# Layer 3 and hyperbolic-map scalar chains: early Ln table load on ScalarE, shorter tanh products, dot products interleaved into the atanh steps

A Trainium2 kernel in raw Bass, reviewed for correctness before it was run.

## The reference

~~~python
import numpy as np
import jax
import jax.numpy as jnp
def _softmax(x, axis=-1):
    return jax.nn.softmax(x, axis=axis)
def _gelu(x):
    return jax.nn.gelu(x, approximate=True)
def _silu(x):
    return jax.nn.silu(x)
def _sigmoid(x):
    return jax.nn.sigmoid(x)
def _layernorm(x, axis=-1, eps=1e-05):
    m = jnp.mean(x, axis=axis, keepdims=True)
    v = jnp.var(x, axis=axis, keepdims=True)
    return (x - m) / jnp.sqrt(v + eps)
def _scatter_add(tgt, idx, src, axis=0):
    return tgt.at[idx].add(src)
def _segment_sum(src, seg, n):
    return jax.ops.segment_sum(src, seg, n)
kernel_name = 'mk_adj_preln_d4_adj_r2_c31503'
def setup_inputs(seed: int=0):
    np.random.seed(seed)
    _w = jnp.asarray
    def _rec_inputs():
        import jax
        import jax.numpy as jnp
        _gk = jax.random.key(seed)
        x = -0.000929 + 1 * jax.random.normal(jax.random.fold_in(_gk, 1), (4096, 128), jnp.float32)
        _a = jax.random.bernoulli(jax.random.fold_in(_gk, 2), 0.00195312, (4096, 4096))
        _a = jnp.logical_or(_a, jnp.swapaxes(_a, -1, -2))
        _a = jnp.logical_or(_a, jnp.eye(4096, dtype=bool))
        _af = _a.astype(jnp.float32)
        adj = _af
        return (x, adj)
    x, adj = _rec_inputs()
    def _L0_gnn_setup():
        import jax, jax.numpy as jnp
        import numpy as np
        N, D = (4096, 128)
        EDGE_PROB = 0.005
        COS_EPS = 1e-08
        key = jax.random.key(seed)
        kx, ka = jax.random.split(key)
        x = jax.random.normal(kx, (N, D), dtype=jnp.float32)
        adj = (jax.random.uniform(ka, (N, N)) < EDGE_PROB).astype(jnp.float32)
        return {'t': jnp.float32(0.0), 'x': x, 'adj': adj, 'alpha': jnp.float32(0.5), 'beta': jnp.float32(1.0)}
    _L0_gnn_all = _L0_gnn_setup()
    _L0_gnn_in = {k: v for k, v in _L0_gnn_all.items() if k in ('t', 'alpha', 'beta')}
    del _L0_gnn_all
    def _L1_gnn_setup():
        import jax, jax.numpy as jnp
        import numpy as np
        N = 4096
        F_IN = 128
        F_OUT = 128
        key = jax.random.key(seed)
        k1, k2, k3, k4, k5 = jax.random.split(key, 5)
        x = jax.random.normal(k1, (N, F_IN), dtype=jnp.float32)
        adj = jax.random.uniform(k2, (N, N), dtype=jnp.float32)
        kernel = jax.random.normal(k3, (F_IN, F_OUT), dtype=jnp.float32) * 0.05
        bias = jax.random.normal(k4, (F_OUT,), dtype=jnp.float32) * 0.05
        beta = jax.random.uniform(k5, (N,), dtype=jnp.float32)
        return {'x': x, 'adj': adj, 'kernel': kernel, 'bias': bias, 'beta': beta}
    _L1_gnn_all = _L1_gnn_setup()
    _L1_gnn_in = {k: v for k, v in _L1_gnn_all.items() if k in ('kernel', 'bias', 'beta')}
    del _L1_gnn_all
    def _L2_gnn_setup():
        import jax, jax.numpy as jnp
        import numpy as np
        N = 8192
        C = 128
        F = 128
        key = jax.random.key(seed)
        k1, k2, k3, k4 = jax.random.split(key, 4)
        X = jax.random.normal(k1, (N, C), dtype=jnp.float32)
        adj = jax.random.uniform(k2, (N, N), dtype=jnp.float32)
        W = jax.random.normal(k3, (C, F), dtype=jnp.float32) * 0.05
        b = jax.random.normal(k4, (F,), dtype=jnp.float32) * 0.05
        return {'X': X, 'adj': adj, 'W': W, 'b': b}
    _L2_gnn_all = _L2_gnn_setup()
    _L2_gnn_in = {k: v for k, v in _L2_gnn_all.items() if k in ('W', 'b')}
    del _L2_gnn_all
    def _L3_gnn_setup():
        import jax, jax.numpy as jnp
        import numpy as np
        EPS = 1e-07
        MAX_TANH = 1.0 - 1e-06
        def _norm(v):
            return jnp.maximum(jnp.linalg.norm(v, axis=-1, keepdims=True), EPS)
        def log_map_zero(y):
            n = _norm(y)
            return jnp.arctanh(jnp.clip(n, 0.0, MAX_TANH)) * y / n
        def exp_map_zero(v):
            n = _norm(v)
            return jnp.tanh(n) * v / n
        def h_add(x, y):
            xy = jnp.sum(x * y, axis=-1, keepdims=True)
            x2 = jnp.sum(x * x, axis=-1, keepdims=True)
            y2 = jnp.sum(y * y, axis=-1, keepdims=True)
            num = (1.0 + 2.0 * xy + y2) * x + (1.0 - x2) * y
            den = 1.0 + 2.0 * xy + x2 * y2
            return num / jnp.maximum(den, EPS)
        def h_mul(x, W):
            return exp_map_zero(log_map_zero(x) @ W)
        key = jax.random.key(seed)
        k1, k2, k3, k4 = jax.random.split(key, 4)
        N, F_IN, F_OUT = (4096, 128, 128)
        x = 0.05 * jax.random.normal(k1, (N, F_IN), dtype=jnp.float32)
        a = (jax.random.uniform(k2, (N, N)) < 0.01).astype(jnp.float32)
        adj = a / jnp.maximum(a.sum(axis=1, keepdims=True), 1.0)
        lim_e = np.sqrt(6.0 / (F_IN + F_IN)) * np.sqrt(2.0)
        lim_l = np.sqrt(6.0 / (2 * F_IN + F_OUT)) * np.sqrt(2.0)
        embed = jax.random.uniform(k3, (F_IN, F_IN), minval=-lim_e, maxval=lim_e, dtype=jnp.float32)
        layer = jax.random.uniform(k4, (2 * F_IN, F_OUT), minval=-lim_l, maxval=lim_l, dtype=jnp.float32)
        embed_bias = jnp.zeros((F_IN,), dtype=jnp.float32)
        layer_bias = jnp.zeros((F_OUT,), dtype=jnp.float32)
        return {'x': x, 'adj': adj, 'embed': embed, 'layer': layer, 'embed_bias': embed_bias, 'layer_bias': layer_bias}
    _L3_gnn_all = _L3_gnn_setup()
    _L3_gnn_in = {k: v for k, v in _L3_gnn_all.items() if k in ('embed', 'layer', 'embed_bias', 'layer_bias')}
    del _L3_gnn_all
    return {'x': x, 'adj': adj, 'L0_gnn_t': _L0_gnn_in['t'], 'L0_gnn_alpha': _L0_gnn_in['alpha'], 'L0_gnn_beta': _L0_gnn_in['beta'], 'L1_gnn_kernel': _L1_gnn_in['kernel'], 'L1_gnn_bias': _L1_gnn_in['bias'], 'L1_gnn_beta': _L1_gnn_in['beta'], 'L2_gnn_W': _L2_gnn_in['W'], 'L2_gnn_b': _L2_gnn_in['b'], 'L3_gnn_embed': _L3_gnn_in['embed'], 'L3_gnn_layer': _L3_gnn_in['layer'], 'L3_gnn_embed_bias': _L3_gnn_in['embed_bias'], 'L3_gnn_layer_bias': _L3_gnn_in['layer_bias']}
def reference(x, adj, L0_gnn_t, L0_gnn_alpha, L0_gnn_beta, L1_gnn_kernel, L1_gnn_bias, L1_gnn_beta, L2_gnn_W, L2_gnn_b, L3_gnn_embed, L3_gnn_layer, L3_gnn_embed_bias, L3_gnn_layer_bias):
    import jax
    import jax.numpy as jnp
    def _L0_gnn_ref(t, x, adj, alpha, beta):
        import jax, jax.numpy as jnp
        import numpy as np
        N, D = (4096, 128)
        EDGE_PROB = 0.005
        COS_EPS = 1e-08
        deg = jnp.clip(adj.sum(axis=1), 1.0)
        dis = deg ** (-0.5)
        adj_norm = dis[:, None] * adj * dis[None, :]
        diffusion = adj_norm @ x - x
        norms = jnp.maximum(jnp.linalg.norm(x, axis=-1), COS_EPS)
        sim = x @ x.T / (norms[:, None] * norms[None, :])
        attn = jax.nn.softmax(beta * sim * adj, axis=1)
        attn = jax.lax.stop_gradient(attn)
        return diffusion + jax.nn.sigmoid(alpha) * (attn @ x - x)
    def _L1_gnn_ref(x, adj, kernel, bias, beta):
        import jax, jax.numpy as jnp
        import numpy as np
        N = 4096
        F_IN = 128
        F_OUT = 128
        inv_deg = 1.0 / (jnp.sum(adj, axis=1) + beta)
        agg = adj @ x + beta[:, None] * x
        out = inv_deg[:, None] * agg @ kernel + bias
        return out
    def _L2_gnn_ref(X, adj, W, b):
        import jax, jax.numpy as jnp
        import numpy as np
        N = 8192
        C = 128
        F = 128
        adj_hat = adj + jnp.eye(adj.shape[0], dtype=adj.dtype)
        d_inv_sqrt = 1.0 / jnp.sqrt(jnp.sum(adj_hat, axis=1))
        adj_norm = adj_hat * d_inv_sqrt[:, None] * d_inv_sqrt[None, :]
        out = adj_norm @ (X @ W) + b
        return jax.nn.relu(out)
    def _L3_gnn_ref(x, adj, embed, layer, embed_bias, layer_bias):
        import jax, jax.numpy as jnp
        import numpy as np
        EPS = 1e-07
        MAX_TANH = 1.0 - 1e-06
        def _norm(v):
            return jnp.maximum(jnp.linalg.norm(v, axis=-1, keepdims=True), EPS)
        def log_map_zero(y):
            n = _norm(y)
            return jnp.arctanh(jnp.clip(n, 0.0, MAX_TANH)) * y / n
        def exp_map_zero(v):
            n = _norm(v)
            return jnp.tanh(n) * v / n
        def h_add(x, y):
            xy = jnp.sum(x * y, axis=-1, keepdims=True)
            x2 = jnp.sum(x * x, axis=-1, keepdims=True)
            y2 = jnp.sum(y * y, axis=-1, keepdims=True)
            num = (1.0 + 2.0 * xy + y2) * x + (1.0 - x2) * y
            den = 1.0 + 2.0 * xy + x2 * y2
            return num / jnp.maximum(den, EPS)
        def h_mul(x, W):
            return exp_map_zero(log_map_zero(x) @ W)
        h = h_mul(x, embed)
        h = h_add(h, embed_bias[None, :])
        neigh = exp_map_zero(adj @ log_map_zero(h))
        out = h_mul(jnp.concatenate((x, neigh), axis=1), layer)
        out = h_add(out, layer_bias[None, :])
        return out
    h = jnp.maximum(_layernorm(x, axis=-1), 0.0)
    x = x + _L0_gnn_ref(L0_gnn_t, h, adj, L0_gnn_alpha, L0_gnn_beta)
    h = jnp.maximum(_layernorm(x, axis=-1), 0.0)
    x = x + _L1_gnn_ref(h, adj, L1_gnn_kernel, L1_gnn_bias, L1_gnn_beta)
    h = jnp.maximum(_layernorm(x, axis=-1), 0.0)
    x = x + _L2_gnn_ref(h, adj, L2_gnn_W, L2_gnn_b)
    h = jnp.maximum(_layernorm(x, axis=-1), 0.0)
    x = x + _L3_gnn_ref(h, adj, L3_gnn_embed, L3_gnn_layer, L3_gnn_embed_bias, L3_gnn_layer_bias)
    return x
_drawn_inputs = setup_inputs
def setup_inputs(seed=0):
    import zlib
    import numpy as np
    out = dict(_drawn_inputs(seed))
    spreads = {'L3_gnn_embed_bias': (0.0, 0.8), 'L3_gnn_layer_bias': (0.0, 0.8)}
    factors = {'L1_gnn_beta': 8.0, 'L3_gnn_embed': 3.164}
    for name, (base, spread) in spreads.items():
        noise = np.random.default_rng([zlib.crc32(name.encode()), seed]).standard_normal(out[name].shape)
        drawn = base * np.exp(spread * noise) if base else spread * noise
        out[name] = jnp.asarray(drawn.astype(out[name].dtype))
    for name, factor in factors.items():
        out[name] = (out[name] * factor).astype(out[name].dtype)
    return out
~~~

## The kernel before

This version passed the check below.

Parts that the change does not touch are left out, as marked.

~~~python
from contextlib import ExitStack
import concourse.bass as bass
from concourse import mybir
F32, F16 = mybir.dt.float32, mybir.dt.float16
U8, U16, F8 = mybir.dt.uint8, mybir.dt.uint16, mybir.dt.float8e4
ALU, ACT = mybir.AluOpType, mybir.ActivationFunctionType
N, D = 4096, 128
P = 128
NB = N // P
NP = NB // 2
BC = 4
NCH = NB // BC
CW = BC * P
HALF = N // 2
NG = 4
GB = NB // NG
RING = 4
PAIRS = NP * NCH
BANKS = 3
DUO_BANKS = 9
CAST_AHEAD = 10
EXTRA_CAST_AT = (40, 72)
SLOTS = 4
UNIT = N // 4
TPU = UNIT // 2 // P
UPC = 4 * BC
SUM_AT = [6, 8, 10, 12, 14]
HD_AT = [7, 9, 11, 13, 15]
LOW_AT = [9, 11, 13, 15]
FILL_AT = [27, 28, 29, 30]
TAIL_AT = [1, 2, 4, 5]
DEGREES_AT = {(4, 8): (0, 4), (6, 8): (4, 7), (7, 4): (7, 8)}
ROOT_AT = {(4, 9): 0, (4, 11): 1, (4, 13): 2, (5, 1): 3, (6, 9): 4, (6, 11): 5, (6, 13): 6,
           (7, 5): 7}
H_SCALE = 4096.0
U_SCALE = 16384.0
W_SCALE = 64.0
B_SCALE = 16.0
A_BYTE = 64.0
A_VALUE = 2.0
E_SHIFT = 10.0
LN_EPS, COS_EPS, EPS = 1e-5, 1e-8, 1e-7
MAX_TANH = 1.0 - 1e-6
QUARTERS = ([(0, q) for q in range(7)] + [(1, q) for q in range(7)] + [(0, 7), (1, 7)]
# ... lines 45 to 53 left out
W_AFTER = (W_0, W_1, [15, 20, 29, 35, 46, 51, 61, 67], [24, 26, 33, 35, 42, 49, 57, 64])
T_AFTER = ((), (), [20, 25, 37, 41, 53, 57, 69, 73], ())
V_AFTER = tuple([t + 1 for t in ts] for ts in T_AFTER)
def program(nc, x_in, adj, alpha, beta, l1_kernel, l1_bias, l1_beta, l2_w, l2_b, embed, layer,
            embed_bias, layer_bias, out):
    ctx = ExitStack()
    with ctx:
        def sb(name, shape, dt=F32):
            return ctx.enter_context(nc.sbuf_tensor(name, shape, dt))
        def sem(name):
            return ctx.enter_context(nc.semaphore(name))
        ds = bass.ds
        adj_t = sb("adj_t", [P, NP, N], U16)
        adj_u8 = adj_t[:, :, :].bitcast(U8).rearrange("p c (i t) -> p c i t", t=2)
        adj_f8 = adj_t[:, :, :].bitcast(F8).rearrange("p c (i t) -> p c i t", t=2)
        x = sb("x", [P, NB, D])
        LO, HI = 0, 1
        h_a = sb("h_a", [P, NB, 2, D + 2], F16)
        stage = sb("stage", [P, 2, HALF])
        h_c = stage[:, :, :].rearrange("p a n -> p (a n)").bitcast(F16).rearrange(
            "p (k r f) -> p k r f", r=2, f=D)
        u_t = sb("u_t", [P, 2, N], F16)
        hw = u_t[:, :, :].rearrange("p a n -> p (a n)").bitcast(F32).rearrange(
            "p (k f) -> p k f", f=D)
        beta_t = u_t[:, :, :].rearrange("p a n -> p (a n)").rearrange(
            "p (k r i) -> p k r i", r=2, i=P)
        bytes8 = sb("bytes8", [P, 2, HALF], U8)
        hd_f = bytes8[:, :, :].bitcast(F32)
        beta_sum = bytes8[:, 1, :].bitcast(F32).rearrange("p (b i) -> p b i", i=P)
        ez = sb("ez", [P, RING, CW])
        e_parts = sb("e_parts", [P, 2, RING, CW], F16)
        agg_sb = ez[:, 0, :]
        hf = ez[:, 1, :].rearrange("p (b f) -> p b f", f=D)
        g_f = ez[:, 2:4, :].rearrange("p a (b f) -> p (a b) f", f=D)
        ep = e_parts[:, :, :, :].rearrange("p a r n -> p (a r n)")
        hs = ep[:, 0:2 * CW].rearrange("p (b r f) -> p b r f", r=2, f=D)
        v0 = ep[:, 2 * CW:6 * CW].bitcast(F32).rearrange("p (b f) -> p b f", f=D)
        act_junk = ep[:, 6 * CW:8 * CW].bitcast(F32).rearrange("p (b f) -> p b f", f=D)
        tmp = bytes8[:, 0, :].bitcast(F32).rearrange("p (b f) -> p b f", f=D)
        ht = bytes8[:, 1, :].bitcast(F16).rearrange("p (b r i) -> p b r i", b=BC, r=2)
        h0f = adj_t[:, :, (NCH - 1) * CW:].bitcast(F32).rearrange("p c (t f) -> p c t f", t=2)
        u0f = adj_t[:, :, 5 * CW:6 * CW].bitcast(F32).rearrange("p c (t f) -> p c t f", t=2)
        att_sb = sb("att_sb", [P, BC, D + 1])
        kernel_sb = sb("kernel_sb", [D, D])
        w_sb = sb("w_sb", [D, D])
        embed_top = sb("embed_top", [D, 2, D])
        layer_bot_sb = sb("layer_bot_sb", [D, D])
        layer_bot = layer_bot_sb[:, :]
        ident32_sb = sb("ident32_sb", [P, P])
        ident32 = ident32_sb[:, :]
        ident16 = sb("ident16", [P, P], F16)
        ident16x2 = sb("ident16x2", [P, P], F16)
        bias_bc = sb("bias_bc", [P, 4, D])
        l1_bias_bc, l2_b_bc, eb_bc, lb_bc = (bias_bc[:, n, :] for n in range(4))
        scal = sb("scal", [P, 12])
        (alpha_c, beta_c, e_alpha, sig_c, sig_h, x_coef, beta_s, shift_c, y2_embed, y2_layer,
         neg_half, half) = (scal[:, n:n + 1] for n in range(12))
        deg_parts = sb("deg_parts", [P, NB, 4])
        cols = sb("cols", [P, 10, NB])
        (deg, dis, inv_deg, beta2, d2, l1b, rs0, nb0, sq_h, norm0) = (
            cols[:, n, :] for n in range(10))
        st = sb("st", [P, GB, 6])
        mv = sb("mv", [P, BC, 2])
        mv0 = sb("mv0", [P, NB, 2])
        small = sb("small", [P, 4, BC])
        rec, ve, rs, nb = (small[:, n, :] for n in range(4))
        PB = 2 * BC
        hyp = att_sb[:, :, :].rearrange("p b f -> p (b f)")[:, 0:26 * PB].rearrange(
            "p (n b) -> p n b", b=PB)
        (n_h, l_h, v_sq, n_v, v_y, a_c, b_c, at_n, at_o, at_t, at_u, at_l, at_w, th_q, th,
         th_a, th_x, x2, a_sq, n_a, n_h2, cat_sq, n_cat, tq, h2_sq, r_a) = (
            hyp[:, n, :] for n in range(26))
        embed16 = att_sb[:, :, :].rearrange("p b f -> p (b f)")[:, 26 * PB:26 * PB + 2 * D].bitcast(
            F16).rearrange("p (r a f) -> p r a f", r=2, a=2)
        ps_s = ctx.enter_context(nc.psum_tensor("ps_s", [P, 4, CW], F32))
        ps_acc = ctx.enter_context(nc.psum_tensor("ps_acc", [P, 2, CW], F32))
        ps_t = ctx.enter_context(nc.psum_tensor("ps_t", [P, 2, CW], F32))
        score_banks = (ps_s[:, 0:2, :], ps_s[:, 2:4, :], ps_t[:, :, :])
        def bank_of(p):
            return p % 2 if p < DUO_BANKS else p % BANKS
        stage4 = stage[:, :, :].rearrange("p a (b n) -> p (a b) n", b=2)
        bytes4 = bytes8[:, :, :].rearrange("p a (b n) -> p (a b) n", b=2)
        def unit_of(n):
            return n // UPC * BC + n % BC, n % UPC // BC
        att_acc = ps_acc[:, :, :].rearrange("p k (b f) -> p (k b) f", b=2)
        w_out = ps_s[:, 0, :].rearrange("p (b f) -> p b f", f=D)
        w_out2 = ps_s[:, :, :].rearrange("p (a r) (b f) -> p a r b f", r=2, f=D)
        prep_out2 = ps_s[:, 2:4, :].rearrange("p a (b r f) -> p (a b) r f", b=2, r=2)
        names = ("params_in stored cast_done ident_ok sig_e col_ok stats_ok "
# ... lines 143 to 146 left out
                 "h_sq_in n_h_ok v_sq_in n_v_ok h2_sq_in n_h2_ok a_sq_in n_a_ok cat_sq_in "
                 "n_cat_ok tanh_in tanh_out ln_in ln_out h2_ok v_ok v_out split_g loop_in loop_out beta_split beta_in "
                 "x_less x_att").split()
        adj_in = [sem(f"adj_in{n}") for n in range(SLOTS)]
        adj_turned = [sem(f"adj_turned{n}") for n in range(SLOTS)]
        x_loaded = [sem(f"x_loaded{n}") for n in range(NG)]
        (params_in, stored, cast_done, ident_ok, sig_e, col_ok, stats_ok,
# ... lines 154 to 157 left out
         h_sq_in, n_h_ok, v_sq_in, n_v_ok, h2_sq_in, n_h2_ok, a_sq_in, n_a_ok, cat_sq_in,
         n_cat_ok, tanh_in, tanh_out, ln_in, ln_out, h2_ok, v_ok, v_out, split_g, loop_in, loop_out,
         beta_split,
         beta_in, x_less, x_att) = (
# ... lines 162 to 165 left out
        N_PARAMS = 12
        def parts_of(buf):
            return h_c if buf else h_a[:, :, :, 0:D]
        PAIR = slice(0, PB)
        def part_cut(pars):
            return slice(BC * pars[0], BC * (pars[-1] + 1))
        def hd_of(m):
            return hd_f[:, m % 2, :].rearrange("p (b f) -> p b f", f=D)
# ... lines 174 to 215 left out
        def _(pool):
# ... lines 217 to 221 left out
            for m, v in ((ident16[:, :], 1.0), (ident16x2[:, :], A_VALUE), (ident32, 1.0)):
                g.affine_select(out=m, in_=m, compare_op=ALU.not_equal, fill=v, base=0,
                                pattern=[[-1, P]], channel_multiplier=1).then_inc(ident_ok, 1)
            g.memset(neg_half, -0.5).then_inc(ident_ok, 1)
            g.memset(half, 0.5).then_inc(ident_ok, 1)
            g.memset(h_a[:, :, LO, D:D + 2], 0.0).then_inc(ident_ok, 1)
            g.memset(h_a[:, :, HI, D:D + 2], 1.0).then_inc(ident_ok, 1)
# ... lines 229 to 231 left out
            def rstd0(n):
                pool.wait_ge(stats_ok, n + 1)
                power(rs0[:, GB * n:GB * (n + 1)], neg_half).then_inc(rstd_ok, 1)
            def norm_u(n):
                pool.wait_ge(sq_ok, n + 1)
                power(norm0[:, GB * n:GB * (n + 1)], neg_half).then_inc(norm_ok, 1)
            def high_h(q):
                pool.wait_ge(relu_ok, q + 1)
# ... lines 240 to 254 left out
            def root_degree(c):
                pool.wait_ge(pow_in, 1 if c < 4 else 2 if c < 7 else 3)
                power(dis[:, BC * c:BC * (c + 1)], neg_half).then_inc(pow_ok, 1)
            rstd0(0)
            rstd0(1)
# ... lines 260 to 290 left out
            pool.wait_ge(pow_in, 4)
            power(d2, neg_half).then_inc(pow_ok, 1)
            def rstd(at):
                pool.wait_ge(l_stats, at + 1)
                power(ve, neg_half).then_inc(l_rstd, 1)
            def root(src, dst, ready, done, count):
                pool.wait_ge(ready, count)
                g.tensor_tensor(dst, src, half.broadcast_to(dst.shape), ALU.pow).then_inc(done, 1)
            def of_chunk(cols, par):
                return cols[:, BC * par:BC * (par + 1)]
# ... lines 301 to 337 left out
            roots_of_pair(NCH // 2 - 1)
            def roots_of_part(i, pars, k):
                for par in pars:
                    root(of_chunk(a_sq, par), of_chunk(n_a, par), a_sq_in, n_a_ok,
                         2 * i + par + 1)
                cut = part_cut(pars)
                root(cat_sq[:, cut], n_cat[:, cut], cat_sq_in, n_cat_ok, k + 1)
                for par in pars:
                    root_v(NCH + 2 * i + par, par)
            with pool.Fori(0, NCH // 2 - 2) as i:
# ... lines 348 to 351 left out
        def _(act):
            a = nc.scalar
            one = lambda v: v.rearrange("(a n) -> a n", a=1).broadcast_to([P, v.shape[0]])
            for dst, src in ((alpha_c, one(alpha)), (beta_c, one(beta)),
                             (kernel_sb[:, :], l1_kernel), (w_sb[:, :], l2_w),
                             (embed_top[:, 0, :], embed), (embed_top[:, 1, :], layer[0:D, :]),
                             (layer_bot, layer[D:2 * D, :]),
                             (l1_bias_bc, one(l1_bias)), (l2_b_bc, one(l2_b)),
                             (eb_bc, one(embed_bias)), (lb_bc, one(layer_bias))):
                act.dma_start(dst, src).then_inc(params_in, 16)
            act.dma_start(l1b.rearrange("p (c t) -> p c t", t=2),
                          l1_beta.rearrange("(c p t) -> p c t", p=P, t=2)).then_inc(params_in, 16)
            def cast_unit(n):
# ... lines 365 to 368 left out
                a.activation(bytes4[:, n % SLOTS, :], stage4[:, n % SLOTS, :], ACT.Copy,
                             scale=A_BYTE, accum_out=deg_parts[:, rows, cq:cq + 1]
                             ).then_inc(cast_done, 1)
            def relu_quarter(q):
# ... lines 373 to 486 left out
            with act.Fori(0, NCH // 2) as i:
                for par in range(2):
                    relu_chunk(2 * i + par, NCH + 2 * i + par)
            def squares(src, dst, scale=1.0, ready=None, count=0):
                act.drain()
                if ready is not None:
                    act.wait_ge(ready, count)
                for b in range(BC):
                    last = a.activation(act_junk[:, b, :], src(b), ACT.Square, scale=scale,
                                        accum_out=dst(b))
                return last
            def squares_h(m):
                squares(lambda b: hf[:, b, :], lambda b: sq_h[:, ds(BC * m + b, 1)],
                        scale=1.0 / H_SCALE).then_inc(h_sq_in, 1)
            def prep_evac(m, par):
                act.wait_ge(prep_done, m + 1)
                back = 1.0 / (H_SCALE * W_SCALE)
                a.activation(v0[:, BC * par:BC * (par + 1), :], prep_out2[:, :, 0, :], ACT.Copy,
                             scale=back).then_inc(v_out, 1)
                squares(lambda b: prep_out2[:, b, 0, :],
                        lambda b: v_sq[:, BC * par + b:BC * par + b + 1],
                        scale=back).then_inc(v_sq_in, 1)
                a.activation(hw[:, ds(BC * m, BC), :], prep_out2[:, :, 1, :], ACT.Copy,
                             scale=back).then_inc(hw_out, 1)
            def ln_step(k, cut=PAIR):
                act.wait_ge(ln_in, k)
                a.activation(at_l[:, cut], at_u[:, cut], ACT.Ln).then_inc(ln_out, 1)
            def tanh_step(k, src, cut=PAIR):
                act.wait_ge(tanh_in, k)
                a.activation(th[:, cut], src, ACT.Tanh).then_inc(tanh_out, 1)
            def squares_h2(i):
                for par in range(2):
                    squares(lambda b: g_f[:, BC * par + b, :],
                            lambda b: h2_sq[:, BC * par + b:BC * par + b + 1],
                            ready=h2_ok, count=2 * i + par + 1
                            ).then_inc(h2_sq_in, 1)
            agg_evac(2 * NCH, ps_acc[:, 0, :])
# ... lines 524 to 534 left out
                prep_evac(m - 1, 1)
                tanh_step(i + 1, n_v)
                agg_evac(2 * NCH + m, ps_acc[:, 0, :])
                squares_h2(i)
                ln_step(2 * i + 2)
                agg_evac(2 * NCH + m + 1, ps_acc[:, 1, :])
                relu_chunk(m, 2 * NCH + m)
                squares_h(m)
                ht_evac(m)
                relu_chunk(m + 1, 2 * NCH + m + 1)
                squares_h(m + 1)
                prep_evac(m, 0)
            i = NCH // 2 - 1
            ht_evac(NCH - 1)
            ln_step(2 * i + 1)
            prep_evac(NCH - 1, 1)
            tanh_step(i + 1, n_v)
            squares_h2(i)
            ln_step(2 * i + 2)
            def layer3_part(i, pars, k):
                banks = (ps_acc[:, 0, :], ps_acc[:, 1, :], ps_t[:, 1, :], ps_t[:, 0, :])
                for par in pars:
                    agg_evac(3 * NCH + 2 * i + par, banks[(2 * i + par) % 4])
                    squares(lambda b: w_out2[:, par, 1, b, :],
                            lambda b: a_sq[:, BC * par + b:BC * par + b + 1],
                            ready=agg_turned, count=2 * i + par + 1
                            ).then_inc(a_sq_in, 1)
                cut = part_cut(pars)
                tanh_step(NCH // 2 + 2 * k + 1, n_a[:, cut], cut)
                for par in pars:
                    squares(lambda b: v0[:, BC * par + b, :],
                            lambda b: v_sq[:, BC * par + b:BC * par + b + 1],
                            ready=v_ok, count=2 * i + par + 1
                            ).then_inc(v_sq_in, 1)
                ln_step(NCH + k + 1, cut)
                tanh_step(NCH // 2 + 2 * k + 2, n_v[:, cut], cut)
            for i in range(NCH // 2 - 2):
                layer3_part(i, (0, 1), i)
            for n in range(4):
                layer3_part(NCH // 2 - 2 + n // 2, (n % 2,), NCH // 2 - 2 + n)
        @block.vector
        def _(dve):
            v = nc.vector
            def stats0(n):
                dve.wait_ge(x_loaded[n], 16)
                for k in range(GB):
                    v.bn_stats(st[:, k, :], x[:, GB * n + k, :])
                dve.drain()
                for k in range(GB):
                    v.bn_aggr(mv0[:, GB * n + k, :], st[:, k, :])
                dve.drain()
                v.tensor_scalar(rs0[:, GB * n:GB * (n + 1)], mv0[:, GB * n:GB * (n + 1), 1],
                                LN_EPS, None, ALU.add).then_inc(stats_ok, 1)
            def scale0(n):
                g = slice(GB * n, GB * (n + 1))
                dve.wait_ge(rstd_ok, n + 1)
                v.scalar_tensor_tensor(nb0[:, g], mv0[:, g, 0], -H_SCALE, rs0[:, g], ALU.mult,
                                       ALU.mult).then_inc(scale_ok, 1)
                v.tensor_scalar(rs0[:, g], rs0[:, g], H_SCALE, None, ALU.mult
                                ).then_inc(scale_ok, 1)
            def square_h(q):
                dve.wait_ge(relu_ok, q + 1)
                for b in range(BC):
                    k = BC * q + b
                    h = h0f[:, k // 2, k % 2, :]
                    v.scalar_tensor_tensor(u0f[:, k // 2, k % 2, :], h,
                                           1.0 / (H_SCALE * H_SCALE), h, ALU.mult,
                                           ALU.mult, accum_out=sq_h[:, k:k + 1])
            def norm0_in(n):
                g = slice(GB * n, GB * (n + 1))
# ... lines 605 to 622 left out
            def beta_columns():
                dve.wait_ge(params_in, 16 * N_PARAMS)
                v.tensor_scalar(beta_s, beta_c, 1.0 / (U_SCALE * U_SCALE * A_BYTE), None, ALU.mult
                                ).then_inc(col_ok, 1)
                v.tensor_scalar(shift_c, beta_c, 0.0, -1.0, ALU.max, ALU.mult)
                dve.drain()
                v.tensor_scalar(shift_c, shift_c, E_SHIFT, None, ALU.add).then_inc(col_ok, 1)
            def gate_columns():
                dve.wait_ge(sig_e, 1)
                v.tensor_scalar(sig_c, e_alpha, 1.0, None, ALU.add)
                dve.drain()
                v.reciprocal(sig_c, sig_c)
                dve.drain()
                v.tensor_scalar(sig_h, sig_c, 1.0 / H_SCALE, None, ALU.mult)
                v.tensor_scalar(x_coef, sig_c, 1.0, -1.0 / H_SCALE, ALU.add, ALU.mult)
                dve.drain()
# ... lines 639 to 653 left out
            def att_evac(c):
# ... lines 655 to 657 left out
                v.reciprocal(rec, att_acc[:, :, D]).then_inc(acc_free, 1)
                v.tensor_scalar(att_sb[:, :, 0:D], att_acc[:, :, 0:D], sig_h, None, ALU.mult
                                ).then_inc(acc_free, 1)
            def att_tail(c, b):
# ... lines 662 to 774 left out
            dve.drain()
            for n, (y, y2) in enumerate(((eb_bc, y2_embed), (lb_bc, y2_layer))):
                v.scalar_tensor_tensor(g_f[:, n, :], y, 1.0, y, ALU.mult, ALU.mult, accum_out=y2)
            v.tensor_scalar(embed16[:, HI, :, :], embed_top[:, :, :], W_SCALE, None, ALU.mult)
            v.tensor_scalar(beta2, l1b, B_SCALE / H_SCALE, None, ALU.mult)
            dve.drain()
            v.scalar_tensor_tensor(embed16[:, LO, :, :], embed_top[:, :, :], W_SCALE,
# ... lines 782 to 787 left out
            dve.drain()
            v.tensor_scalar(inv_deg, inv_deg, 1.0 / B_SCALE, None, ALU.mult)
            dve.drain()
            def update_x(col, src, m):
# ... lines 792 to 796 left out
            def norm_stats(m):
# ... lines 798 to 803 left out
                dve.drain()
                v.tensor_scalar(ve, mv[:, :, 1], LN_EPS, None, ALU.add).then_inc(l_stats, 1)
            def norm_scale(L, m):
                dve.wait_ge(l_rstd, NCH * L + m + 1)
# ... lines 808 to 810 left out
                else:
                    v.tensor_scalar(rs, ve, H_SCALE, None, ALU.mult)
                dve.drain()
                v.scalar_tensor_tensor(nb, mv[:, :, 0], -1.0, rs, ALU.mult, ALU.mult
# ... lines 815 to 825 left out
            def layer0_step(m, first=False):
# ... lines 827 to 832 left out
                v.tensor_copy(hm[:, :, HI, :], hf)
                v.tensor_tensor(tmp, hf, beta2[:, ds(BC * m, BC)].unsqueeze(2)
                                .broadcast_to([P, BC, D]), ALU.mult)
                dve.drain()
                v.tensor_tensor(hm[:, :, LO, :], hf, hm[:, :, HI, :], ALU.subtract
                                ).then_inc(l_split, 1)
                if not first:
                    dve.wait_ge(beta_in, 32 * m)
                split(hs, tmp, beta_split)
            layer0_step(0, True)
            with dve.Fori(0, NCH - 1) as i:
                layer0_step(i + 1)
            def beta_add(m, bank):
                kb = ds(BC * m, BC)
                v.tensor_tensor(beta_sum, beta_t[:, kb, HI, :], beta_t[:, kb, LO, :], ALU.add)
                dve.drain()
                dve.wait_ge(agg_done, NCH + m + 1)
                v.scalar_tensor_tensor(agg_sb, bank, B_SCALE / (H_SCALE * A_VALUE),
                                       beta_sum.rearrange("p b i -> p (b i)"), ALU.mult, ALU.add
                                       ).then_inc(agg_out, 1)
            def layer1_step(m, par):
                beta_add(m, ps_acc[:, par, :])
                dve.wait_ge(w_done, NCH + m + 2)
                dve.wait_ge(bias_in, m + 1)
                update_x(inv_deg, w_out, m)
                norm_stats(m)
                norm_scale(1, m)
                split_h(1, m)
            dve.wait_ge(beta_in, 32 * NCH)
            with dve.Fori(0, NCH // 2) as i:
                for par in range(2):
                    layer1_step(2 * i + par, par)
            def atanh_begin(n, factor, cut=PAIR):
                v.tensor_scalar(at_n[:, cut], n[:, cut], EPS, MAX_TANH, ALU.max, ALU.min)
                v.tensor_scalar(n[:, cut], n[:, cut], EPS, None, ALU.max)
                dve.drain()
                v.tensor_scalar(at_o[:, cut], at_n[:, cut], -1.0, 1.0, ALU.mult, ALU.add)
                dve.drain()
                v.reciprocal(at_o[:, cut], at_o[:, cut])
                dve.drain()
                v.scalar_tensor_tensor(at_t[:, cut], at_n[:, cut], 2.0, at_o[:, cut], ALU.mult,
                                       ALU.mult)
                dve.drain()
                v.tensor_scalar(at_u[:, cut], at_t[:, cut], 1.0, None, ALU.add).then_inc(ln_in, 1)
                dve.drain()
                v.scalar_tensor_tensor(at_w[:, cut], at_u[:, cut], -1.0, n[:, cut], ALU.add,
                                       ALU.mult)
                dve.drain()
                v.reciprocal(at_w[:, cut], at_w[:, cut])
                dve.drain()
                v.scalar_tensor_tensor(at_w[:, cut], at_t[:, cut], 0.5 * factor, at_w[:, cut],
                                       ALU.mult, ALU.mult)
                dve.drain()
            def atanh_end(dst, k, cut=PAIR):
                dve.wait_ge(ln_out, k)
                v.tensor_tensor(dst[:, cut], at_l[:, cut], at_w[:, cut], ALU.mult)
                dve.drain()
            def dot_with(y, ready, count, pars=(0, 1)):
                for par in pars:
                    dve.wait_ge(ready, count + par + 1)
                    for b in range(BC * par, BC * (par + 1)):
                        v.scalar_tensor_tensor(tmp[:, b % BC, :], v0[:, b, :], 1.0, y,
                                               ALU.mult, ALU.mult, accum_out=v_y[:, b:b + 1])
                    dve.drain()
            def exp_map_add(scale, y2, at, k_tanh, pars=(0, 1)):
                cut = part_cut(pars)
                dve.wait_ge(n_v_ok, at + pars[-1] + 1)
                v.tensor_tensor(n_v[:, cut], n_v[:, cut], scale[:, cut], ALU.mult)
                dve.drain()
                v.tensor_scalar(n_v[:, cut], n_v[:, cut], EPS, None, ALU.max).then_inc(tanh_in, 1)
                dve.drain()
                v.reciprocal(th_q[:, cut], n_v[:, cut])
                dve.drain()
                v.tensor_tensor(th_q[:, cut], th_q[:, cut], scale[:, cut], ALU.mult)
                dve.drain()
                v.scalar_tensor_tensor(th_a[:, cut], v_y[:, cut], 2.0, th_q[:, cut], ALU.mult,
                                       ALU.mult)
                v.tensor_tensor(th_x[:, cut], v_sq[:, cut], th_q[:, cut], ALU.mult)
                dve.drain()
                v.tensor_tensor(th_x[:, cut], th_x[:, cut], th_q[:, cut], ALU.mult)
                dve.drain()
                dve.wait_ge(tanh_out, k_tanh)
                v.tensor_tensor(th_q[:, cut], th_q[:, cut], th[:, cut], ALU.mult)
                v.tensor_tensor(th_a[:, cut], th_a[:, cut], th[:, cut], ALU.mult)
                v.tensor_tensor(th_x[:, cut], th_x[:, cut], th[:, cut], ALU.mult)
                dve.drain()
                v.tensor_tensor(x2[:, cut], th_x[:, cut], th[:, cut], ALU.mult)
                v.tensor_scalar(a_c[:, cut], th_a[:, cut], 1.0, None, ALU.add)
                dve.drain()
                v.scalar_tensor_tensor(b_c[:, cut], x2[:, cut], y2, a_c[:, cut], ALU.mult, ALU.add)
                v.scalar_tensor_tensor(th_q[:, cut], a_c[:, cut], y2, th_q[:, cut], ALU.add,
                                       ALU.mult)
                v.tensor_scalar(x2[:, cut], x2[:, cut], -1.0, 1.0, ALU.mult, ALU.add)
                dve.drain()
                v.tensor_scalar(b_c[:, cut], b_c[:, cut], EPS, None, ALU.max)
                dve.drain()
                v.reciprocal(b_c[:, cut], b_c[:, cut])
                dve.drain()
                v.tensor_tensor(a_c[:, cut], th_q[:, cut], b_c[:, cut], ALU.mult)
                v.tensor_tensor(b_c[:, cut], b_c[:, cut], x2[:, cut], ALU.mult)
                dve.drain()
            def layer2_x(m):
                dve.wait_ge(w_done, 2 * NCH + m + 2)
                for b in range(BC):
                    v.scalar_tensor_tensor(tmp[:, b, :], w_out[:, b, :],
                                           d2[:, ds(BC * m + b, 1)], l2_b_bc, ALU.mult, ALU.add)
                dve.drain()
                xc = x[:, ds(BC * m, BC), :]
                v.scalar_tensor_tensor(xc, tmp, 0.0, xc, ALU.max, ALU.add)
                dve.drain()
                norm_stats(m)
            def embed_begin(i):
                dve.wait_ge(n_h_ok, 2 * i + 2)
                atanh_begin(n_h, 1.0)
                atanh_end(l_h, 2 * i + 1)
                dot_with(eb_bc, v_out, 2 * i)
                exp_map_add(l_h, y2_embed, 2 * i, i + 1)
                for b in range(PB):
                    v.tensor_scalar(g_f[:, b, :], eb_bc, b_c[:, b:b + 1], None, ALU.mult)
                dve.drain()
                for b in range(PB):
                    last = v.scalar_tensor_tensor(g_f[:, b, :], v0[:, b, :], a_c[:, b:b + 1],
                                                  g_f[:, b, :], ALU.mult, ALU.add)
                    if b % BC == BC - 1:
                        last.then_inc(h2_ok, 1)
            def log_begin(i):
                dve.wait_ge(n_h2_ok, 2 * i + 2)
                atanh_begin(n_h2, H_SCALE)
            def log_end(i, par):
                cut = slice(BC * par, BC * (par + 1))
# ... lines 963 to 968 left out
                norm_scale(2, m)
                split_h(2, m)
            with dve.Fori(0, NCH // 2 - 1) as i:
                m = 2 * i + 2
                embed_begin(i)
                layer2_x(m)
                log_begin(i)
                norm_scale(2, m)
                atanh_end(l_h, 2 * i + 2)
                split_h(2, m)
                layer2_x(m + 1)
                log_end(i, 0)
                norm_scale(2, m + 1)
                log_end(i, 1)
                split_h(2, m + 1)
            embed_begin(NCH // 2 - 1)
            log_begin(NCH // 2 - 1)
            atanh_end(l_h, NCH)
            log_end(NCH // 2 - 1, 0)
            log_end(NCH // 2 - 1, 1)
            def layer3_part(i, pars, k):
                cut = part_cut(pars)
                blocks = range(BC * pars[0], BC * (pars[-1] + 1))
                dve.wait_ge(n_a_ok, 2 * i + pars[-1] + 1)
                v.tensor_scalar(n_a[:, cut], n_a[:, cut], EPS, None, ALU.max
                                ).then_inc(tanh_in, 1)
                dve.drain()
                v.reciprocal(r_a[:, cut], n_a[:, cut])
                dve.drain()
                v.tensor_tensor(cat_sq[:, cut], r_a[:, cut], r_a[:, cut], ALU.mult)
                dve.drain()
                v.tensor_tensor(cat_sq[:, cut], cat_sq[:, cut], a_sq[:, cut], ALU.mult)
                dve.drain()
                dve.wait_ge(tanh_out, NCH // 2 + 2 * k + 1)
                v.tensor_tensor(tq[:, cut], th[:, cut], r_a[:, cut], ALU.mult)
                v.tensor_tensor(cat_sq[:, cut], cat_sq[:, cut], th[:, cut], ALU.mult)
                dve.drain()
                v.tensor_tensor(cat_sq[:, cut], cat_sq[:, cut], th[:, cut], ALU.mult)
                dve.drain()
                v.tensor_tensor(cat_sq[:, cut], cat_sq[:, cut],
                                sq_h[:, ds(PB * i + cut.start, len(blocks))], ALU.add
                                ).then_inc(cat_sq_in, 1)
                dve.wait_ge(w_done, 3 * NCH + 2 * i + pars[-1] + 2)
                for b in blocks:
                    last = v.scalar_tensor_tensor(v0[:, b, :], w_out2[:, b // BC, 0, b % BC, :],
                                                  tq[:, b:b + 1],
                                                  hw[:, ds(PB * i + b, 1), :]
                                                  .rearrange("p a f -> p (a f)"),
                                                  ALU.mult, ALU.add)
                    if b % BC == BC - 1:
                        last.then_inc(v_ok, 1)
                dve.drain()
                dve.wait_ge(n_cat_ok, k + 1)
                atanh_begin(n_cat, 1.0, cut)
                dot_with(lb_bc, v_ok, 2 * i, pars)
                atanh_end(l_h, NCH + k + 1, cut)
                exp_map_add(l_h, y2_layer, NCH + 2 * i, NCH // 2 + 2 * k + 2, pars)
                for par in pars:
                    for b in range(BC * par, BC * (par + 1)):
                        xb = x[:, ds(PB * i + b, 1), :].rearrange("p a f -> p (a f)")
                        v.scalar_tensor_tensor(xb, lb_bc, b_c[:, b:b + 1], xb, ALU.mult, ALU.add)
                    dve.drain()
                    for b in range(BC * par, BC * (par + 1)):
                        xb = x[:, ds(PB * i + b, 1), :].rearrange("p a f -> p (a f)")
                        last = v.scalar_tensor_tensor(xb, v0[:, b, :], a_c[:, b:b + 1], xb,
                                                      ALU.mult, ALU.add)
                    last.then_inc(x_done, 1)
            with dve.Fori(0, NCH // 2 - 2) as i:
                layer3_part(i, (0, 1), i)
            for n in range(4):
                layer3_part(NCH // 2 - 2 + n // 2, (n % 2,), NCH // 2 - 2 + n)
        @block.tensor
        def _(pe):
            t = nc.tensor
            pe.wait_ge(ident_ok, 10)
            def turn_u(q):
                pe.wait_ge(u_ok, q + 1)
                if q >= 2:
                    pe.wait_ge(ut_ok, q - 1)
                for k in range(BC * q, BC * (q + 1)):
                    last = t.transpose(ps_t[:, q % 2, P * (k % BC):P * (k % BC + 1)],
                                       u0f[:, k // 2, k % 2, :], ident32)
                last.then_inc(ut_ps, 1)
            def scores(p):
# ... lines 1053 to 1112 left out
            def aggregate(L, c, q):
# ... lines 1114 to 1134 left out
                if c < (4 if L == 3 else 2):
                    ready, n = ((hd_ok, 0), (l_split, 1), (l_split, NCH + 1), (split_g, 0))[L]
                    pe.wait_ge(ready, n + q + 1)
                if L >= 2 and q == c:
                    pe.wait_ge((loop_in, loop_out)[L - 2], c + 1)
# ... lines 1140 to 1155 left out
            def weights(L, m):
# ... lines 1157 to 1168 left out
                else:
# ... lines 1170 to 1173 left out
                    else:
                        pe.wait_ge(v_ok, m - 1)
                    for b in range(BC):
                        last = t.transpose(w_out2[:, m % 2, 1, b, :],
# ... lines 1178 to 1213 left out
_INS = ["x", "adj", "L0_gnn_alpha", "L0_gnn_beta", "L1_gnn_kernel", "L1_gnn_bias", "L1_gnn_beta",
        "L2_gnn_W", "L2_gnn_b", "L3_gnn_embed", "L3_gnn_layer", "L3_gnn_embed_bias",
        "L3_gnn_layer_bias"]
def kernel(**inputs):
# ... lines 1218 to 1222 left out
    for n in _INS:
# ... lines 1224 to 1226 left out
        args.append(nc.dram_tensor(f"in_{n}", v.shape, mybir.dt.from_np(v.dtype),
                                   kind="ExternalInput").ap())
    out = nc.dram_tensor("out_0", (N, D), F32, kind="ExternalOutput").ap()
# ... lines 1230 to 1233 left out
~~~

## The change

The change shortens the serial VectorE chain in the layer 3 tail and in the shared exponential-map helper. The tanh factor is folded into `th_q` and `tq` once, so the later products need fewer instructions and drains. The bias dot products run in the gaps before the drains of `atanh_begin`. A throwaway `Ln` on ScalarE brings the table in before the real `ln_step` needs it.

~~~diff
--- before.py
+++ after.py
@@ -104,11 +104,11 @@
         ident16 = sb("ident16", [P, P], F16)
         ident16x2 = sb("ident16x2", [P, P], F16)
         bias_bc = sb("bias_bc", [P, 4, D])
         l1_bias_bc, l2_b_bc, eb_bc, lb_bc = (bias_bc[:, n, :] for n in range(4))
-        scal = sb("scal", [P, 12])
+        scal = sb("scal", [P, 13])
         (alpha_c, beta_c, e_alpha, sig_c, sig_h, x_coef, beta_s, shift_c, y2_embed, y2_layer,
-         neg_half, half) = (scal[:, n:n + 1] for n in range(12))
+         neg_half, half, ln_first) = (scal[:, n:n + 1] for n in range(13))
         deg_parts = sb("deg_parts", [P, NB, 4])
         cols = sb("cols", [P, 10, NB])
         (deg, dis, inv_deg, beta2, d2, l1b, rs0, nb0, sq_h, norm0) = (
             cols[:, n, :] for n in range(10))
@@ -560,8 +560,9 @@
                             ready=agg_turned, count=2 * i + par + 1
                             ).then_inc(a_sq_in, 1)
                 cut = part_cut(pars)
                 tanh_step(NCH // 2 + 2 * k + 1, n_a[:, cut], cut)
+                a.activation(ln_first, half, ACT.Ln)
                 for par in pars:
                     squares(lambda b: v0[:, BC * par + b, :],
                             lambda b: v_sq[:, BC * par + b:BC * par + b + 1],
                             ready=v_ok, count=2 * i + par + 1
@@ -861,9 +862,9 @@
             dve.wait_ge(beta_in, 32 * NCH)
             with dve.Fori(0, NCH // 2) as i:
                 for par in range(2):
                     layer1_step(2 * i + par, par)
-            def atanh_begin(n, factor, cut=PAIR):
+            def atanh_begin(n, factor, cut=PAIR, between=lambda step: None):
                 v.tensor_scalar(at_n[:, cut], n[:, cut], EPS, MAX_TANH, ALU.max, ALU.min)
                 v.tensor_scalar(n[:, cut], n[:, cut], EPS, None, ALU.max)
                 dve.drain()
                 v.tensor_scalar(at_o[:, cut], at_n[:, cut], -1.0, 1.0, ALU.mult, ALU.add)
@@ -873,27 +874,33 @@
                 v.scalar_tensor_tensor(at_t[:, cut], at_n[:, cut], 2.0, at_o[:, cut], ALU.mult,
                                        ALU.mult)
                 dve.drain()
                 v.tensor_scalar(at_u[:, cut], at_t[:, cut], 1.0, None, ALU.add).then_inc(ln_in, 1)
+                between(0)
                 dve.drain()
                 v.scalar_tensor_tensor(at_w[:, cut], at_u[:, cut], -1.0, n[:, cut], ALU.add,
                                        ALU.mult)
+                between(1)
                 dve.drain()
                 v.reciprocal(at_w[:, cut], at_w[:, cut])
+                between(2)
                 dve.drain()
                 v.scalar_tensor_tensor(at_w[:, cut], at_t[:, cut], 0.5 * factor, at_w[:, cut],
                                        ALU.mult, ALU.mult)
+                between(3)
                 dve.drain()
             def atanh_end(dst, k, cut=PAIR):
                 dve.wait_ge(ln_out, k)
                 v.tensor_tensor(dst[:, cut], at_l[:, cut], at_w[:, cut], ALU.mult)
                 dve.drain()
-            def dot_with(y, ready, count, pars=(0, 1)):
-                for par in pars:
+            def dot(y, b):
+                v.scalar_tensor_tensor(tmp[:, b % BC, :], v0[:, b, :], 1.0, y, ALU.mult, ALU.mult,
+                                       accum_out=v_y[:, b:b + 1])
+            def dot_with(y, ready, count):
+                for par in (0, 1):
                     dve.wait_ge(ready, count + par + 1)
                     for b in range(BC * par, BC * (par + 1)):
-                        v.scalar_tensor_tensor(tmp[:, b % BC, :], v0[:, b, :], 1.0, y,
-                                               ALU.mult, ALU.mult, accum_out=v_y[:, b:b + 1])
+                        dot(y, b)
                     dve.drain()
             def exp_map_add(scale, y2, at, k_tanh, pars=(0, 1)):
                 cut = part_cut(pars)
                 dve.wait_ge(n_v_ok, at + pars[-1] + 1)
@@ -904,21 +911,17 @@
                 v.reciprocal(th_q[:, cut], n_v[:, cut])
                 dve.drain()
                 v.tensor_tensor(th_q[:, cut], th_q[:, cut], scale[:, cut], ALU.mult)
                 dve.drain()
+                dve.wait_ge(tanh_out, k_tanh)
+                v.tensor_tensor(th_q[:, cut], th_q[:, cut], th[:, cut], ALU.mult)
+                dve.drain()
                 v.scalar_tensor_tensor(th_a[:, cut], v_y[:, cut], 2.0, th_q[:, cut], ALU.mult,
                                        ALU.mult)
                 v.tensor_tensor(th_x[:, cut], v_sq[:, cut], th_q[:, cut], ALU.mult)
                 dve.drain()
-                v.tensor_tensor(th_x[:, cut], th_x[:, cut], th_q[:, cut], ALU.mult)
-                dve.drain()
-                dve.wait_ge(tanh_out, k_tanh)
-                v.tensor_tensor(th_q[:, cut], th_q[:, cut], th[:, cut], ALU.mult)
-                v.tensor_tensor(th_a[:, cut], th_a[:, cut], th[:, cut], ALU.mult)
-                v.tensor_tensor(th_x[:, cut], th_x[:, cut], th[:, cut], ALU.mult)
-                dve.drain()
-                v.tensor_tensor(x2[:, cut], th_x[:, cut], th[:, cut], ALU.mult)
                 v.tensor_scalar(a_c[:, cut], th_a[:, cut], 1.0, None, ALU.add)
+                v.tensor_tensor(x2[:, cut], th_x[:, cut], th_q[:, cut], ALU.mult)
                 dve.drain()
                 v.scalar_tensor_tensor(b_c[:, cut], x2[:, cut], y2, a_c[:, cut], ALU.mult, ALU.add)
                 v.scalar_tensor_tensor(th_q[:, cut], a_c[:, cut], y2, th_q[:, cut], ALU.add,
                                        ALU.mult)
@@ -994,17 +997,14 @@
                                 ).then_inc(tanh_in, 1)
                 dve.drain()
                 v.reciprocal(r_a[:, cut], n_a[:, cut])
                 dve.drain()
-                v.tensor_tensor(cat_sq[:, cut], r_a[:, cut], r_a[:, cut], ALU.mult)
-                dve.drain()
-                v.tensor_tensor(cat_sq[:, cut], cat_sq[:, cut], a_sq[:, cut], ALU.mult)
-                dve.drain()
                 dve.wait_ge(tanh_out, NCH // 2 + 2 * k + 1)
                 v.tensor_tensor(tq[:, cut], th[:, cut], r_a[:, cut], ALU.mult)
-                v.tensor_tensor(cat_sq[:, cut], cat_sq[:, cut], th[:, cut], ALU.mult)
-                dve.drain()
-                v.tensor_tensor(cat_sq[:, cut], cat_sq[:, cut], th[:, cut], ALU.mult)
+                dve.drain()
+                v.tensor_tensor(cat_sq[:, cut], tq[:, cut], a_sq[:, cut], ALU.mult)
+                dve.drain()
+                v.tensor_tensor(cat_sq[:, cut], cat_sq[:, cut], tq[:, cut], ALU.mult)
                 dve.drain()
                 v.tensor_tensor(cat_sq[:, cut], cat_sq[:, cut],
                                 sq_h[:, ds(PB * i + cut.start, len(blocks))], ALU.add
                                 ).then_inc(cat_sq_in, 1)
@@ -1018,10 +1018,13 @@
                     if b % BC == BC - 1:
                         last.then_inc(v_ok, 1)
                 dve.drain()
                 dve.wait_ge(n_cat_ok, k + 1)
-                atanh_begin(n_cat, 1.0, cut)
-                dot_with(lb_bc, v_ok, 2 * i, pars)
+                dve.wait_ge(v_ok, 2 * i + pars[-1] + 1)
+                def dots(step):
+                    for par in pars:
+                        dot(lb_bc, BC * par + step)
+                atanh_begin(n_cat, 1.0, cut, dots)
                 atanh_end(l_h, NCH + k + 1, cut)
                 exp_map_add(l_h, y2_layer, NCH + 2 * i, NCH // 2 + 2 * k + 2, pars)
                 for par in pars:
                     for b in range(BC * par, BC * (par + 1)):
~~~

## The check

The check is the build for the chip, then a run in the instruction-level simulator with its race detector on. The run must end, and the outputs must be finite and agree with the reference within bounds. The ways it can end:

A. it passes
B. a data race: two accesses to the same memory (SBUF, PSUM or DRAM) that nothing orders, a PSUM bank conflict among them
C. a semaphore race: a wait that different increments can meet, or an increment or clear that is not ordered with a wait and can change what the wait sees
D. deadlock or hang: instructions wait on each other for ever, whether the build finds the cycle, the simulator stops, or the run times out
E. NaN or inf turns up in an output or on the way
F. wrong values: finite, but they differ from the reference by more than the check allows
G. a read of memory that was never written or still holds another tile's data, or an access out of bounds
H. the build refuses the kernel: no space, an operand or instruction that the hardware rules do not allow, or a check of the builder such as low-precision accumulation
I. the chip stops the program with an error

## The review, before the run

**Algebra of `exp_map_add`.** The old code built `th_x = v_sq*q*q*th`, then `x2 = th_x*th`. The new code sets `q' = q*th`, `th_a = 2*v_y*q'`, `th_x = v_sq*q'` and `x2 = th_x*q'`. The values are the same up to rounding. Each read of `th_q`, `th_x` or `th_a` follows a `dve.drain()`. `th` is read only after `dve.wait_ge(tanh_out, k_tanh)`. The wait moves earlier, but `tanh_in` is still incremented before it and only VectorE-local work is skipped, so no cycle appears.

**`cat_sq`.** `tq*a_sq*tq` equals the old `r_a²*a_sq*th²`. The read of `a_sq` now falls after the tanh wait. ScalarE rewrites `a_sq` in a later part only after its `squares` on `v0` waits on `v_ok`. VectorE raises `v_ok` after the `cat_sq` chain, so this write-after-read is ordered.

**Reuse of `th`.** ScalarE overwrites `th` only after another `tanh_in`, which VectorE issues after its last read. Safe.

**Counts.** `v_ok` rises once per par. The new wait `2 * i + pars[-1] + 1` gives 2 and 4 in the two pair trips. It gives 5, 6, 7, 8 in the four single parts. `ln_in`, `tanh_in`, `cat_sq_in` and `x_done` keep their counts.

**The dummy `Ln`.** `a.activation(ln_first, half, ACT.Ln)` computes ln(0.5), which is finite. `half` is written once on Pool under `ident_ok`. TensorE waits for `ident_ok` at 10, and ScalarE later waits on TensorE, so the read is ordered. Successive writes of `ln_first` are separated by the `act.drain()` that opens `squares`. `scal` grows by 4 bytes per partition. The visible tensors total about 227,400 of 229,376 bytes, so space is tight but moves very little.

**Shapes and indices.** The four `between` calls give steps 0 to 3, so `BC * par + step` covers every block once. `v_y` columns are distinct and are consumed in `exp_map_add` several drains later. `dot_with` loses `pars`, and the visible remaining caller uses both pars. The closure runs at once, so `pars` is bound correctly.

**Least trusted place: `tmp` inside `dots`.** `dot` writes its elementwise result to `tmp[:, b % BC, :]`. In the loop `dve.Fori(0, NCH // 2 - 2)`, `pars` is `(0, 1)`. Step 0 therefore issues `dot(lb_bc, 0)` and then `dot(lb_bc, 4)`, and both write `tmp[:, 0, :]`. Steps 1, 2 and 3 do the same with slots 1, 2 and 3.

Nothing stands between the two writes. The drain comes only after `between(step)` returns, and neither dot carries a semaphore. The old `dot_with` ran par 0 over four distinct slots, drained, then ran par 1. That inner drain was not needed for `v_y`, which is read much later; its visible effect was to separate the two uses of `tmp`.

The rest of the kernel follows the same discipline:
- `act_junk` has one slot per block, and `squares` drains before reusing it.
- `square_h` discards into a separate block of `u0f` each time.
- The bias norms discard into `g_f[:, n, :]`.

No visible code rewrites the same bytes on one engine without a drain or a wait. Write-after-read without a drain is common where the second instruction updates the same view in place, as with `n` in `atanh_begin`, so that form is evidently accepted. Write-after-write has no such precedent.

The values are harmless, since `tmp` is discarded here and only `accum_out` matters. The Trainium skill's VectorE page says its drain is a start-to-start gap and not a data-visibility fence, with a semaphore needed for same-engine read-after-write. A detector that holds a write as pending until a drain or wait would report the second dot. A detector that trusts in-order writes on one engine would accept it, and then the change passes. The four single-par tail parts do not repeat a slot.

Chances: A 38%, B 53%, C 2%, D 2%, E 1%, F 1%, G 1%, H 2%, I 0%.

Forecast: B

## The result

The version failed with a data race.

~~~text
RaceCondition: Single-core race (core 0)
WRITE(bytes8) without proper synchronization with prior op WRITE(bytes8) which is DVE instruction #1347, but this WRITE is only synchronized with DVE instructions through #1345.
Prior Instruction I-5090 : DVE TensorScalarPtr out=[dt.float32@bytes8_set:[[1024, 128], [1, 128]], dt.float32@att_sb_set+32:[[516, 128], [1, 1]]] in=[dt.float32@e_parts_set+512:[[2048, 128], [1, 128]], 1, dt.float32@bias_bc_set+384:[[512, 128], [1, 128]]] op0=AluOpType.mult reverse0=False op1=AluOpType.mult reverse1=False apply_transpose=False is_tensor_scalar_addr=False is_scalar_tensor_tensor=True is_tensor_tensor_scan=False negate_second_output=False 
Current Instruction I-5091 : DVE TensorScalarPtr out=[dt.float32@bytes8_set:[[1024, 128], [1, 128]], dt.float32@att_sb_set+36:[[516, 128], [1, 1]]] in=[dt.float32@e_parts_set+1024:[[2048, 128], [1, 128]], 1, dt.float32@bias_bc_set+384:[[512, 128], [1, 128]]] op0=AluOpType.mult reverse0=False op1=AluOpType.mult reverse1=False apply_transpose=False is_tensor_scalar_addr=False is_scalar_tensor_tensor=True is_tensor_tensor_scan=False negate_second_output=False 
~~~

## The repair

A later version passed the same check. Against the failing version:

~~~diff
--- before.py
+++ after.py
@@ -886,26 +886,26 @@
                 dve.drain()
                 v.scalar_tensor_tensor(at_w[:, cut], at_t[:, cut], 0.5 * factor, at_w[:, cut],
                                        ALU.mult, ALU.mult)
                 between(3)
                 dve.drain()
             def atanh_end(dst, k, cut=PAIR):
                 dve.wait_ge(ln_out, k)
                 v.tensor_tensor(dst[:, cut], at_l[:, cut], at_w[:, cut], ALU.mult)
                 dve.drain()
-            def dot(y, b):
-                v.scalar_tensor_tensor(tmp[:, b % BC, :], v0[:, b, :], 1.0, y, ALU.mult, ALU.mult,
+            def dot(y, b, spare):
+                v.scalar_tensor_tensor(spare, v0[:, b, :], 1.0, y, ALU.mult, ALU.mult,
                                        accum_out=v_y[:, b:b + 1])
             def dot_with(y, ready, count):
                 for par in (0, 1):
                     dve.wait_ge(ready, count + par + 1)
                     for b in range(BC * par, BC * (par + 1)):
-                        dot(y, b)
+                        dot(y, b, tmp[:, b % BC, :])
                     dve.drain()
             def exp_map_add(scale, y2, at, k_tanh, pars=(0, 1)):
                 cut = part_cut(pars)
                 dve.wait_ge(n_v_ok, at + pars[-1] + 1)
                 v.tensor_tensor(n_v[:, cut], n_v[:, cut], scale[:, cut], ALU.mult)
                 dve.drain()
                 v.tensor_scalar(n_v[:, cut], n_v[:, cut], EPS, None, ALU.max).then_inc(tanh_in, 1)
                 dve.drain()
                 v.reciprocal(th_q[:, cut], n_v[:, cut])
@@ -1016,19 +1016,19 @@
                                                   .rearrange("p a f -> p (a f)"),
                                                   ALU.mult, ALU.add)
                     if b % BC == BC - 1:
                         last.then_inc(v_ok, 1)
                 dve.drain()
                 dve.wait_ge(n_cat_ok, k + 1)
                 dve.wait_ge(v_ok, 2 * i + pars[-1] + 1)
                 def dots(step):
                     for par in pars:
-                        dot(lb_bc, BC * par + step)
+                        dot(lb_bc, BC * par + step, g_f[:, BC * par + step, :])
                 atanh_begin(n_cat, 1.0, cut, dots)
                 atanh_end(l_h, NCH + k + 1, cut)
                 exp_map_add(l_h, y2_layer, NCH + 2 * i, NCH // 2 + 2 * k + 2, pars)
                 for par in pars:
                     for b in range(BC * par, BC * (par + 1)):
                         xb = x[:, ds(PB * i + b, 1), :].rearrange("p a f -> p (a f)")
                         v.scalar_tensor_tensor(xb, lb_bc, b_c[:, b:b + 1], xb, ALU.mult, ALU.add)
                     dve.drain()
                     for b in range(BC * par, BC * (par + 1)):
~~~

## Why

The fault is in the new `dots` closure together with the new `dot`. `dot` discards its elementwise product into `tmp[:, b % BC, :]`, and `dots(step)` calls it once for each par:

`for par in pars:`
`    dot(lb_bc, BC * par + step)`

In the paired body, `dve.Fori(0, NCH // 2 - 2)` with `pars` equal to `(0, 1)`, step 0 calls it with b = 0 and then b = 4. Since BC is 4, `b % BC` is 0 both times, so both instructions write the same 128 floats of `tmp`. No drain, wait or other instruction stands between them. The drain in `atanh_begin` comes only after `between(0)` has returned.

The tool text names exactly this pair:
- Both outputs are `bytes8_set:[[1024, 128], [1, 128]]` at offset 0. `tmp` is the first row of `bytes8` viewed as float32, so this is slot 0.
- The accumulator outputs are `att_sb_set+32` and `att_sb_set+36`. `v_y` is column group 4 of `hyp` with PB = 8, so block 0 sits at 4·8 + 0 = 32 and block 4 at 36.
- The inputs are `e_parts_set+512` and `e_parts_set+1024`. `v0` starts at 2·CW halves, which is 512 floats, and block 4 lies 4·128 floats further on.
- `bias_bc_set+384` is `lb_bc`, the fourth row of 128.

The prior write is DVE instruction #1347, and the current one is synchronized only through #1345. The last drain before the pair stands ahead of the `at_u` instruction, so it covers neither `at_u` nor the first dot. That agrees with the numbers, although the message does not print #1346.

The version before wrote the same `tmp` slots for both pars and passed. Its `dot_with` ran four distinct slots, drained, and only then ran the other par. The change kept the slot formula `b % BC` but reordered the calls by step, which put the two users of one slot side by side.

Steps 1, 2 and 3 repeat the pattern on slots 1, 2 and 3. The four single-par tail parts issue one dot per step, with a drain after each, so they do not collide.

The repair gives `dot` a `spare` argument, and `dots` passes `g_f[:, BC * par + step, :]`. `g_f` is `ez[:, 2:4, :]` cut into eight blocks, so b = 0 and b = 4 write different memory. Every later use of the same block in the printed code lies behind several drains. This removes the overlap itself and does not merely quiet the report.

The edits to the signature of `dot` and to the `dot_with` call only carry the argument. `dot_with` still uses `tmp`, safely, because its drain between the pars is still there. The repair leaves the early `Ln`, the folded `th_q`, the `tq` form of `cat_sq` and the moved `v_ok` wait as they were, and the later version passed with them.

A second way would be a `dve.drain()` between the two pars inside `dots`. It is not run, and it would put back some of the waiting that the change set out to hide.

Both of the loop's two trips execute this pair in the same way, so the report comes from the first. The evidence does not show every earlier reader of `g_f`, because `log_end` is partly left out. That reusing `g_f` is ordered rests on the passing run.

## On a chip

Probably only the checker objects: no printed code reads the product left in `tmp` by `dots`, and the two `accum_out` columns differ, so either write order gives the same outputs. The Trainium skill's page "VectorE: DVE Perf Modes" measures stale same-engine reads after writes with no semaphore, but gives no measurement for two writes to the same bytes. No run on a chip is shown.

## The review in hindsight

The review was right in both letter and place. The deciding step was expanding `dots` with real block numbers: "Step 0 therefore issues `dot(lb_bc, 0)` and then `dot(lb_bc, 4)`, and both write `tmp[:, 0, :]`." It then compared this with the old `dot_with` and saw that its inner drain had been the thing separating the two uses of `tmp`.

The survey of `act_junk`, `u0f` and `g_f` as discard targets raised the suspicion further: the visible kernel gives each discarded product its own slot or drains first.

One support was weaker than it looked. The skill statement it cited covers a read after a write on the same engine, while the pair here is a write after a write. What the detector would do with that pair therefore stayed an inference from the kernel's habits, and the review's 38% for a pass reflects this fairly.

## What to carry to other kernels

When a loop nest is reordered to fill gaps, expand every index that wraps, such as `b % BC`, in the new order and look for two writes to one slot with no drain between them. A discarded output is still a write: this simulator's race detector reported two unordered VectorE writes to the same bytes even though no printed code reads them. When a drain disappears in a rewrite, list every buffer it separated, scratch included, and check that the writes to each between two drains go to distinct slots.
